# Blank-row filling of the expert row table moved from up-front strips to one run of rows behind each expert's last row, split between two DMA queues

A Trainium2 kernel in raw Bass, reviewed for correctness before it was run.

## The reference

~~~python
import numpy as np
import jax
import jax.numpy as jnp
def _softmax(x, axis=-1):
    return jax.nn.softmax(x, axis=axis)
def _gelu(x):
    return jax.nn.gelu(x, approximate=True)
def _silu(x):
    return jax.nn.silu(x)
def _sigmoid(x):
    return jax.nn.sigmoid(x)
def _layernorm(x, axis=-1, eps=1e-05):
    m = jnp.mean(x, axis=axis, keepdims=True)
    v = jnp.var(x, axis=axis, keepdims=True)
    return (x - m) / jnp.sqrt(v + eps)
def _scatter_add(tgt, idx, src, axis=0):
    return tgt.at[idx].add(src)
def _segment_sum(src, seg, n):
    return jax.ops.segment_sum(src, seg, n)
kernel_name = 'mk_seq_preln_d1_jaxref_r8_760494'
def setup_inputs(seed: int=0):
    np.random.seed(seed)
    _w = jnp.asarray
    def _L0_attn_setup():
        import jax, jax.numpy as jnp
        import numpy as np
        from jax import lax
        DIM = 256
        NK = 8
        NV = 16
        DK = 64
        DV = 64
        KCONV = 4
        KEY_DIM = NK * DK
        VAL_DIM = NV * DV
        CONV_DIM = 2 * KEY_DIM + VAL_DIM
        B = 1
        T = 256
        EPS = 1e-06
        def _l2norm(x, eps=1e-06):
            return x * lax.rsqrt(jnp.sum(x * x, -1, keepdims=True) + eps)
        def _gated_delta_rule(q, k, v, g, beta):
            def step(S, inp):
                q_t, k_t, v_t, g_t, b_t = inp
                S = S * jnp.exp(g_t)[..., None, None]
                pred = jnp.einsum('bhk,bhkv->bhv', k_t, S)
                delta = (v_t - pred) * b_t[..., None]
                S = S + k_t[..., None] * delta[..., None, :]
                o = jnp.einsum('bhk,bhkv->bhv', q_t, S)
                return (S, o)
            Bn, H, Tn, dk = q.shape
            dv = v.shape[-1]
            S0 = jnp.zeros((Bn, H, dk, dv), q.dtype)
            xs = (jnp.moveaxis(q, 2, 0), jnp.moveaxis(k, 2, 0), jnp.moveaxis(v, 2, 0), jnp.moveaxis(g, 2, 0), jnp.moveaxis(beta, 2, 0))
            _, out = lax.scan(step, S0, xs)
            return jnp.moveaxis(out, 0, 2)
        key = jax.random.key(seed)
        ks = jax.random.split(key, 8)
        s = 0.02
        return {'x': jax.random.normal(ks[0], (B, T, DIM), jnp.float32), 'W_qkv': jax.random.normal(ks[1], (CONV_DIM, DIM), jnp.float32) * s, 'W_z': jax.random.normal(ks[2], (VAL_DIM, DIM), jnp.float32) * s, 'W_b': jax.random.normal(ks[3], (NV, DIM), jnp.float32) * s, 'W_a': jax.random.normal(ks[4], (NV, DIM), jnp.float32) * s, 'W_out': jax.random.normal(ks[5], (DIM, VAL_DIM), jnp.float32) * s, 'conv_w': jax.random.normal(ks[6], (CONV_DIM, 1, KCONV), jnp.float32) * 0.5, 'dt_bias': jnp.ones((NV,), jnp.float32), 'A_log': jnp.log(jax.random.uniform(ks[7], (NV,), jnp.float32, 0.001, 16.0)), 'norm_weight': jnp.ones((DV,), jnp.float32)}
    _L0_attn_in = _L0_attn_setup()
    def _L0_ffn_setup():
        import jax, jax.numpy as jnp
        import numpy as np
        from jax import lax
        H = 256
        I = 128
        E = 32
        K = 4
        SH_I = 256
        EPS = 1e-06
        def _rmsnorm(x, w, eps=EPS):
            var = jnp.mean(jnp.square(x.astype(jnp.float32)), axis=-1, keepdims=True)
            return (x * lax.rsqrt(var + eps)).astype(x.dtype) * w
        key = jax.random.key(seed)
        ks = jax.random.split(key, 8)
        s = lambda d: 1.0 / np.sqrt(d)
        return {'x': jax.random.normal(ks[0], (2, 256, H), jnp.float32), 'norm_w': jnp.ones((H,), jnp.float32), 'router_w': jax.random.normal(ks[1], (E, H), jnp.float32) * s(H), 'w1': jax.random.normal(ks[2], (E, H, 2 * I), jnp.float32) * s(H), 'w2': jax.random.normal(ks[3], (E, I, H), jnp.float32) * s(I), 'sg': jax.random.normal(ks[4], (H, SH_I), jnp.float32) * s(H), 'su': jax.random.normal(ks[5], (H, SH_I), jnp.float32) * s(H), 'sd': jax.random.normal(ks[6], (SH_I, H), jnp.float32) * s(SH_I)}
    _L0_ffn_in = _L0_ffn_setup()
    _d = {'L0_attn_x': _L0_attn_in['x'], 'L0_attn_W_qkv': _L0_attn_in['W_qkv'], 'L0_attn_W_z': _L0_attn_in['W_z'], 'L0_attn_W_b': _L0_attn_in['W_b'], 'L0_attn_W_a': _L0_attn_in['W_a'], 'L0_attn_W_out': _L0_attn_in['W_out'], 'L0_attn_conv_w': _L0_attn_in['conv_w'], 'L0_attn_dt_bias': _L0_attn_in['dt_bias'], 'L0_attn_A_log': _L0_attn_in['A_log'], 'L0_attn_norm_weight': _L0_attn_in['norm_weight'], 'L0_ffn_norm_w': _L0_ffn_in['norm_w'], 'L0_ffn_router_w': _L0_ffn_in['router_w'], 'L0_ffn_w1': _L0_ffn_in['w1'], 'L0_ffn_w2': _L0_ffn_in['w2'], 'L0_ffn_sg': _L0_ffn_in['sg'], 'L0_ffn_su': _L0_ffn_in['su'], 'L0_ffn_sd': _L0_ffn_in['sd']}
    _x0 = _d['L0_attn_x']
    _d['L0_attn_x'] = jax.random.normal(jax.random.fold_in(jax.random.key(seed), 1), (1, 2048, 256), dtype=_x0.dtype)
    del _x0
    return _d
def reference(L0_attn_x, L0_attn_W_qkv, L0_attn_W_z, L0_attn_W_b, L0_attn_W_a, L0_attn_W_out, L0_attn_conv_w, L0_attn_dt_bias, L0_attn_A_log, L0_attn_norm_weight, L0_ffn_norm_w, L0_ffn_router_w, L0_ffn_w1, L0_ffn_w2, L0_ffn_sg, L0_ffn_su, L0_ffn_sd):
    def _L0_attn_ref(x, W_qkv, W_z, W_b, W_a, W_out, conv_w, dt_bias, A_log, norm_weight):
        import jax, jax.numpy as jnp
        import numpy as np
        from jax import lax
        DIM = 256
        NK = 8
        NV = 16
        DK = 64
        DV = 64
        KCONV = 4
        KEY_DIM = NK * DK
        VAL_DIM = NV * DV
        CONV_DIM = 2 * KEY_DIM + VAL_DIM
        B = 1
        T = 256
        EPS = 1e-06
        def _l2norm(x, eps=1e-06):
            return x * lax.rsqrt(jnp.sum(x * x, -1, keepdims=True) + eps)
        def _gated_delta_rule(q, k, v, g, beta):
            def step(S, inp):
                q_t, k_t, v_t, g_t, b_t = inp
                S = S * jnp.exp(g_t)[..., None, None]
                pred = jnp.einsum('bhk,bhkv->bhv', k_t, S)
                delta = (v_t - pred) * b_t[..., None]
                S = S + k_t[..., None] * delta[..., None, :]
                o = jnp.einsum('bhk,bhkv->bhv', q_t, S)
                return (S, o)
            Bn, H, Tn, dk = q.shape
            dv = v.shape[-1]
            S0 = jnp.zeros((Bn, H, dk, dv), q.dtype)
            xs = (jnp.moveaxis(q, 2, 0), jnp.moveaxis(k, 2, 0), jnp.moveaxis(v, 2, 0), jnp.moveaxis(g, 2, 0), jnp.moveaxis(beta, 2, 0))
            _, out = lax.scan(step, S0, xs)
            return jnp.moveaxis(out, 0, 2)
        Bx, Tx, _ = x.shape
        qkv = x @ W_qkv.T
        h = jnp.pad(qkv.transpose(0, 2, 1), ((0, 0), (0, 0), (KCONV - 1, 0)))
        h = lax.conv_general_dilated(h, conv_w, (1,), 'VALID', dimension_numbers=('NCH', 'OIH', 'NCH'), feature_group_count=CONV_DIM)
        qkv = jax.nn.silu(h).transpose(0, 2, 1)
        z = (x @ W_z.T).reshape(Bx, Tx, NV, DV)
        beta = jax.nn.sigmoid(x @ W_b.T)
        g = -jnp.exp(A_log) * jax.nn.softplus(x @ W_a.T + dt_bias)
        q, k, v = jnp.split(qkv, [KEY_DIM, 2 * KEY_DIM], axis=-1)
        q = q.reshape(Bx, Tx, NK, DK)
        k = k.reshape(Bx, Tx, NK, DK)
        v = v.reshape(Bx, Tx, NV, DV)
        r = NV // NK
        q = jnp.repeat(q, r, axis=2)
        k = jnp.repeat(k, r, axis=2)
        q = _l2norm(q.transpose(0, 2, 1, 3)) * DK ** (-0.5)
        k = _l2norm(k.transpose(0, 2, 1, 3))
        v = v.transpose(0, 2, 1, 3)
        y = _gated_delta_rule(q, k, v, g.transpose(0, 2, 1), beta.transpose(0, 2, 1))
        y = y.transpose(0, 2, 1, 3)
        yn = y * lax.rsqrt(jnp.mean(y * y, -1, keepdims=True) + EPS)
        yn = norm_weight * yn * jax.nn.silu(z)
        return yn.reshape(Bx, Tx, VAL_DIM) @ W_out.T
    def _L0_ffn_ref(x, norm_w, router_w, w1, w2, sg, su, sd):
        import jax, jax.numpy as jnp
        import numpy as np
        from jax import lax
        H = 256
        I = 128
        E = 32
        K = 4
        SH_I = 256
        EPS = 1e-06
        def _rmsnorm(x, w, eps=EPS):
            var = jnp.mean(jnp.square(x.astype(jnp.float32)), axis=-1, keepdims=True)
            return (x * lax.rsqrt(var + eps)).astype(x.dtype) * w
        B, S, _ = x.shape
        residual = x
        h = _rmsnorm(x, norm_w)
        flat = h.reshape(-1, H)
        T = flat.shape[0]
        logits = flat.astype(jnp.float32) @ router_w.T
        scores = jax.nn.softmax(logits, axis=-1)
        topk_w, topk_ids = lax.top_k(scores, K)
        topk_w = topk_w / jnp.sum(topk_w, axis=-1, keepdims=True)
        ids = topk_ids.reshape(-1)
        sort_idx = jnp.argsort(ids)
        tok_idx = sort_idx // K
        xs = jnp.take(flat, tok_idx, axis=0)
        group_sizes = jnp.bincount(ids, length=E).astype(jnp.int32)
        gu = lax.ragged_dot(xs, w1, group_sizes)
        g, u = jnp.split(gu, 2, axis=-1)
        act = jax.nn.silu(g) * u
        ys = lax.ragged_dot(act, w2, group_sizes)
        y = jnp.zeros((T * K, H), ys.dtype).at[sort_idx].set(ys)
        routed = jnp.sum(y.reshape(T, K, H) * topk_w[..., None].astype(ys.dtype), axis=1)
        shared = jax.nn.silu(flat @ sg) * (flat @ su) @ sd
        out = residual + (routed + shared).reshape(B, S, H)
        return out
    x = L0_attn_x
    x = x + _L0_attn_ref(_layernorm(x, axis=-1), L0_attn_W_qkv, L0_attn_W_z, L0_attn_W_b, L0_attn_W_a, L0_attn_W_out, L0_attn_conv_w, L0_attn_dt_bias, L0_attn_A_log, L0_attn_norm_weight)
    x = x + _L0_ffn_ref(_layernorm(x, axis=-1), L0_ffn_norm_w, L0_ffn_router_w, L0_ffn_w1, L0_ffn_w2, L0_ffn_sg, L0_ffn_su, L0_ffn_sd)
    return x
_drawn_inputs = setup_inputs
def setup_inputs(seed=0):
    import zlib
    import numpy as np
    out = dict(_drawn_inputs(seed))
    spreads = {'L0_attn_dt_bias': (1.0, 0.6),
     'L0_attn_norm_weight': (1.0, 0.6),
     'L0_ffn_norm_w': (1.0, 0.2)}
    factors = {'L0_attn_W_b': 5.438, 'L0_attn_W_a': 8.0}
    for name, (base, spread) in spreads.items():
        noise = np.random.default_rng([zlib.crc32(name.encode()), seed]).standard_normal(out[name].shape)
        drawn = base * np.exp(spread * noise) if base else spread * noise
        out[name] = jnp.asarray(drawn.astype(out[name].dtype))
    for name, factor in factors.items():
        out[name] = (out[name] * factor).astype(out[name].dtype)
    return out
~~~

## The kernel before

This version passed the check below.

Parts that the change does not touch are left out, as marked.

~~~python
from contextlib import ExitStack
import concourse.bass as bass
from concourse import mybir
F32 = mybir.dt.float32
I32 = mybir.dt.int32
U32 = mybir.dt.uint32
ACT = mybir.ActivationFunctionType
ALU = mybir.AluOpType
X = mybir.AxisListType.X
P = 128
T, DIM = 2048, 256
KD = DIM // P
NB = T // P
NP = NB // 2
NK, NV, DH = 8, 16, 64
C = 64
KT = NK // 2
KR = NV // 2
NC = T // C
H = C // 2
TAPS = 4
QKV = 2 * NK * DH + NV * DH
ZD = NV * DH
UT = ZD // P
W2 = 2 * P
WX = W2 + TAPS - 1
RP = min(P, NB * NV)
RG = NB * NV // RP
E, I, TOPK = 32, 128, 4
EV = E + 2
UNIT = KD * 2 * I + DIM
STRIDE = T + P
WIDE = DIM + 2
TILES = TOPK * T // P + E - 1
SLOTS = 16
AHEAD = 8
COUNTS_AT = 2 * SLOTS
ON_PE = (2, 3, 6, 7, 10, 11)
ON_DVE = tuple(b for b in range(0, T // P, 2) if b not in ON_PE)
LN_EPS, EPS = 1e-5, 1e-6
MAGIC = 0x5F3759DF
EL = 2 * (H - 1)
TURNS = 4
GROUPS = ((0, 2), (2, NB // 2), (NB // 2, NB)) if NB > 4 else ((0, 2), (2, NB))
SOON = max(NB - 4, 1)
TILE_ORDER = (4, 5, 6, 7, 0, 1, 2, 3) + tuple(range(8, 16))
ITEMS = [("shared", b) for b in range(NB)] + [("tile", j) for j in range(TILES)]
PAIR = 93.38
STEADY = {
    "dload": [(-48.4, 0), (-45.6, 1), (-41.7, 2), (-33.8, 3)],
    "nd": [(-36.7, 0), (27.1, 1), (30.8, 2), (35.3, 3)],
    "proj": [(-31.5, 0, 0), (-30.5, 0, 1), (-26, 1, 0), (-25, 1, 1), (-21.2, 2, 0), (-20.2, 2, 1), (-11.6, 3, 0), (-10.5, 3, 1),
          (-3.1, 4, 0), (-2, 4, 1), (-1, 5, 0), (0.1, 5, 1), (10.6, 6, 0), (11.6, 6, 1), (24, 7, 0), (25, 7, 1)],
    "xload": [(-30.4,)],
    "blank": [(-30.4,)],
    "mul": [(-29.2, 0, 0), (-28.8, 0, 1), (-23.7, 1, 0), (-23.3, 1, 1), (-18.9, 2, 0), (-18.5, 2, 1), (-9.3, 3, 0), (-8, 3, 1),
          (-0.2, 4, 0), (0.3, 4, 1), (1.3, 5, 0), (1.8, 5, 1), (12.8, 6, 0), (13.3, 6, 1), (26.2, 7, 0), (26.7, 7, 1)],
    "scan": [(-29.1, 0), (33.5, 1), (34.8, 2), (36.6, 3)],
    "tap": [(-25.7, 0), (-20.4, 1), (-17.6, 2), (-7.3, 3), (4, 4), (7.5, 5), (14, 6), (27.5, 7)],
    "silu": [(-22.7, 0), (-17.4, 1), (-4.6, 2), (-3.3, 3), (7, 4), (10.6, 5), (17.1, 6), (37.8, 7)],
    "ss": [(-6.7, 0), (8.5, 1)],
    "ssq": [(-4.4, 0), (12.2, 1)],
    "rpow": [(24.2, 0)],
    "kt": [(27.3, 0), (28.5, 1)],
# ... lines 65 to 112 left out
    "ht": [(179.6, 0), (222, 1)],
    "htb": [(180.3, 0), (222.6, 1)],
    "rt": [(183, 0), (223.7, 1)],
    "mx": [(183.8, 0), (224.6, 1)],
    "ex": [(184.8, 0), (225.3, 1)],
    "tk": [(186.7, 0), (227.3, 1)],
    "rank": [(193.8, 0), (231.9, 1)],
    "slot": [(197.1, 0), (234, 1)],
    "send": [(199.1, 0), (235.3, 1)],
    "blanks": [(199.2, 0), (235.3, 1)],
}
END_0 = {
    "dload": [(-48.4, 0), (-45.6, 1), (-41.7, 2), (-33.8, 3)],
    "nd": [(-36.7, 0), (27.1, 1), (30.8, 2), (35.3, 3)],
    "proj": [(-31.5, 0, 0), (-30.5, 0, 1), (-26, 1, 0), (-25, 1, 1), (-21.2, 2, 0), (-20.2, 2, 1), (-11.6, 3, 0), (-10.5, 3, 1),
          (-3.1, 4, 0), (-2, 4, 1), (-1, 5, 0), (0.1, 5, 1), (10.6, 6, 0), (11.6, 6, 1), (24, 7, 0), (25, 7, 1)],
    "xload": [(-30.4,)],
    "blank": [(-30.4,)],
    "mul": [(-29.2, 0, 0), (-28.8, 0, 1), (-23.7, 1, 0), (-23.3, 1, 1), (-18.9, 2, 0), (-18.5, 2, 1), (-9.3, 3, 0), (-8, 3, 1),
          (-0.2, 4, 0), (0.3, 4, 1), (1.3, 5, 0), (1.8, 5, 1), (12.8, 6, 0), (13.3, 6, 1), (26.2, 7, 0), (26.7, 7, 1)],
    "scan": [(-29.1, 0), (33.5, 1), (34.8, 2), (36.6, 3)],
    "tap": [(-25.7, 0), (-20.4, 1), (-17.6, 2), (-7.3, 3), (4, 4), (7.5, 5), (14, 6), (27.5, 7)],
    "silu": [(-22.7, 0), (-17.4, 1), (-4.6, 2), (-3.3, 3), (7, 4), (10.6, 5), (17.1, 6), (37.8, 7)],
    "ss": [(-6.7, 0), (8.5, 1)],
    "ssq": [(-4.4, 0), (12.2, 1)],
    "rpow": [(24.2, 0)],
    "kt": [(27.3, 0), (28.5, 1)],
# ... lines 140 to 187 left out
    "ht": [(177.6, 0), (223.1, 1)],
    "htb": [(178.2, 0), (223.9, 1)],
    "rt": [(178.8, 0), (226.3, 1)],
    "mx": [(180.2, 0), (227.2, 1)],
    "ex": [(180.9, 0), (227.9, 1)],
    "tk": [(182.9, 0), (229.9, 1)],
    "rank": [(185.6, 0), (232.7, 1)],
    "slot": [(187.6, 0), (233.7, 1)],
    "send": [(188.9, 0), (235, 1)],
    "blanks": [(189, 0), (235.1, 1)],
}
END_1 = {
    "dload": [(-48.4, 0), (-45.6, 1), (-41.7, 2), (-33.8, 3)],
    "nd": [(-36.7, 0), (27.1, 1), (30.8, 2), (35.3, 3)],
    "proj": [(-31.5, 0, 0), (-30.5, 0, 1), (-26, 1, 0), (-25, 1, 1), (-21.2, 2, 0), (-20.2, 2, 1), (-11.6, 3, 0), (-10.5, 3, 1),
          (-3.1, 4, 0), (-2, 4, 1), (-1, 5, 0), (0.1, 5, 1), (10.6, 6, 0), (11.6, 6, 1), (24, 7, 0), (25, 7, 1)],
    "xload": [(-30.4,)],
    "blank": [(-30.4,)],
    "mul": [(-29.2, 0, 0), (-28.8, 0, 1), (-23.7, 1, 0), (-23.3, 1, 1), (-18.9, 2, 0), (-18.5, 2, 1), (-9.3, 3, 0), (-8, 3, 1),
          (-0.2, 4, 0), (0.3, 4, 1), (1.3, 5, 0), (1.8, 5, 1), (12.8, 6, 0), (13.3, 6, 1), (26.2, 7, 0), (26.7, 7, 1)],
    "scan": [(-29.1, 0), (33.5, 1), (34.8, 2), (36.6, 3)],
    "tap": [(-25.7, 0), (-20.4, 1), (-17.6, 2), (-7.3, 3), (4, 4), (7.5, 5), (14, 6), (27.5, 7)],
    "silu": [(-22.7, 0), (-17.4, 1), (-4.6, 2), (-3.3, 3), (7, 4), (10.6, 5), (17.1, 6), (37.8, 7)],
    "ss": [(-6.7, 0), (8.5, 1)],
    "ssq": [(-4.4, 0), (12.2, 1)],
    "rpow": [(24.2, 0)],
    "kt": [(27.3, 0), (28.5, 1)],
# ... lines 215 to 262 left out
    "ht": [(165.9, 0), (188.9, 1)],
    "htb": [(166.9, 0), (190, 1)],
    "rt": [(167.5, 0), (190.5, 1)],
    "mx": [(169, 0), (192, 1)],
    "ex": [(169.7, 0), (192.7, 1)],
    "tk": [(171.7, 0), (194.7, 1)],
    "rank": [(174.3, 0), (197.4, 1)],
    "slot": [(176.1, 0), (199.2, 1)],
    "send": [(177.5, 0), (200.5, 1)],
    "blanks": [(177.5, 0), (200.5, 1)],
}
ENDING = [END_0, END_1]
PER_CHUNK = ("kqs", "ebload", "ktb", "v", "ks", "qs", "r", "sd", "u", "up", "ue", "ku", "su", "au", "oe")
PER_BLOCK = ("osq", "nin", "npow", "yn", "yt", "yg", "op", "x2", "xin", "lnp", "xn", "rmp", "hh", "base", "hr", "ht", "htb", "rt", "mx", "ex",
             "tk", "rank", "slot", "send", "blanks")
FILL = ("nin", "yn", "op", "x2", "xn", "hh", "rt", "mx", "tk", "rank", "slot")
def opening():
    out = [("norm", 0), ("turnx", 0)] + [("proj", 0, s, i) for s in range(2) for i in range(2)]
    for g in range(1, len(GROUPS)):
        out += [("norm", g), ("turnx", g)]
        if g == 1:
            out += [("mul", 0, s, i) for s in range(2) for i in range(2)]
    return out + [(name, 0, s) for s in range(2) for name in ("tap", "sum", "silu")] + [("gate", 0)]
GATES = [(("tap", 0, 2), [("gate", 1)]),
# ... lines 287 to 289 left out
HELD = {item: cause for c in range(4) for item, cause in (
    (("dload", 1, c), ("nt", 0, c)), (("scan", 1, c), ("dload", 1, c)), (("nd", 1, c), ("scan", 1, c - 2))) if cause[2] >= 0}
def schedule():
# ... lines 293 to 313 left out
    for item in first:
# ... lines 315 to 321 left out
                out.append(("late", 0))
        if item == ("tc", NP - 1):
            out.append(("early", 0))
        if not before and item[0] in FILL and item[1] >= NB - 2 and step < SOON:
            out.append(("experts", step))
            step += 1
    out += [("lists", 0), ("experts", step), ("rows", 0), ("experts", step + 1), ("table", 0)]
    return out + [("experts", n) for n in range(step + 2, len(ITEMS) + 2)]
SCHEDULE = schedule()
BLANKS = {item: t for t, item in enumerate([item for item in SCHEDULE if item[0] in ("blank", "blanks")][:NB + 1])}
AFTER_SUM = {"ht": "htb_in", "rt": "rt_in", "rank": "rank_in"}
def freed_by(name, p=0, *ix):
    if name == "proj":
        return [("tap", 6 * (8 * p + ix[0]) + 5 + ix[1])]
    if name == "ss":
        return [("ssq_out", 2 * p + ix[0] + 1)]
    if name == "kt":
        return [("kn_out", 2 * p + ix[0] + 1)]
    if name == "kb":
# ... lines 341 to 362 left out
TURN, LAST = banks_in_turn()
# ... lines 364 to 373 left out
def gated_delta_moe(nc, x, w_qkv, w_z, w_ab, w_out, conv_w, dt_bias, a_log, head_w, ffn_w, w_router, w12, out):
    ctx = ExitStack()
    with ctx:
        def sem(name):
            return ctx.enter_context(nc.semaphore(name))
        def sb(name, *dims, dt=F32):
            t = ctx.enter_context(nc.sbuf_tensor(name, [P] + list(dims), dt))
            return t[(slice(None),) * (len(dims) + 1)]
        def region(name, size):
            whole, used = sb(name, size), [0]
            def carve(*dims):
# ... lines 385 to 391 left out
                return a.rearrange(f"p ({' '.join(names)}) -> p {' '.join(names)}", **dict(zip(names, dims))) if len(dims) > 1 else a
            def rewind(at=0):
                used[0] = at
            def here():
                return used[0]
            return whole, carve, rewind, here
        base = nc.dram_tensor("base", (T, DIM), F32).ap()
        slotted = nc.dram_tensor("slotted", (E * STRIDE + P, WIDE), F32).ap()
        picked = nc.dram_tensor("picked", (TOPK * T, DIM), F32).ap()
        xtd = nc.dram_tensor("xtd", (KD, P, T + TAPS - 1), F32).ap()
        htd = nc.dram_tensor("htd", (KD, P, T), F32).ap()
        tab = nc.dram_tensor("tab", (2, NC * KR, P), F32).ap()
# ... lines 404 to 496 left out
        row = sb("row", 3, DIM)
        hr = sb("hr", TOPK, WIDE)
        htb = sb("htb", KD, P)
        rt = sb("rt", 3, E)
        idx = sb("idx", 8, dt=U32)
        hot = sb("hot", TOPK, E)
        cnt = sb("cnt", 6, E)
        cnti = sb("cnti", 2, E, dt=I32)
        slotf = sb("slotf", TOPK)
        slots = sb("slots", TOPK, dt=U32)
        dest = sb("dest", TOPK)
        blank = sb("blank", WIDE)
        lane = sb("lane", 8)
        table = sb("table", 2, P, dt=I32)
        iota = sb("iota", E)
        expert_at = sb("expert_at", E)
        ps = [ctx.enter_context(nc.psum_tensor(f"ps{n}", [P, 512], F32)) for n in range(8)]
        banks = [t[:, :] for t in ps]
        W = banks[0:TURNS]
        W3, KS, QS, UR = banks[TURNS:8]
        KU = UR
        O, U = (KS, QS), (UR, W[3])
        by_rank = slotted[0:E * STRIDE, :].rearrange("(e r) w -> r e w", e=E)
        s_in, s_wq, s_w, s_pool, s_vch = (sem(n) for n in ("inputs_loaded", "projection_loaded", "weights_loaded", "pool_steps", "vector_steps"))
        s_x0 = [sem(f"x_loaded_{g}") for g in range(len(GROUPS))]
        s_xt = [sem(f"xt_loaded_{k}") for k in range(3)]
        s_d = [sem(f"decay_loaded_{k}") for k in range(4)]
        s_eb = [sem(f"key_decay_loaded_{k}") for k in range(2)]
        s_ew = [sem(f"experts_loaded_{k}") for k in range(2)]
        s_x = [sem(f"tile_rows_in_{k}") for k in range(SLOTS)]
        s_y = [sem(f"tile_rows_sent_{k}") for k in range(SLOTS)]
        s_f = [sem(f"picked_in_{k}") for k in range(NB // 2)]
        s_o = [sem(f"out_stored_{k}") for k in range(2)]
        s_late = [sem(f"results_in_{k}") for k in range(2)]
        S = {n: sem(n) for n in (
# ... lines 532 to 544 left out
        def conv_to(p, s_):
            if s_ < 4:
                return kqn[:, p % 2, s_ // 2, 2 * (s_ % 2):2 * (s_ % 2) + 2, :]
            return vraw[:, p % 2, 2 * (s_ - 4):2 * (s_ - 3), :]
        def by_head(ap):
            return ap.rearrange("p (kr d) -> p kr d", kr=KR)
        block = ctx.enter_context(nc.Block())
        @block.sync
        def _(sp):
# ... lines 554 to 566 left out
            sp.wait_ge(S["consts"], 2)
            sp.dma_start(slotted[E * STRIDE:E * STRIDE + P, :], blank).then_inc(S["blank_sent"], 16)
            sp.wait_ge(S["xt_out"], NB // 2)
            for k in range(KD):
                sp.dma_start(xtd[k, :, TAPS - 1:T + TAPS - 1], xts[:, k, :]).then_inc(S["xt_stored"], 16)
# ... lines 572 to 620 left out
                lo, hi = parts[k][0] * UNIT, parts[k][1] * UNIT
                sp.dma_start(arena[:, lo:hi], w12[:, lo:hi]).then_inc(s_ew[k], 16)
            def load_results(k, lo, hi):
                sp.wait_ge(S["base_stored"], 16 * hi)
                sp.wait_ge(S["ht_stored"], 16 * hi)
                sp.dma_start(hts[:, :, lo * P:hi * P], htd[:, :, lo * P:hi * P].rearrange("k p t -> p k t")).then_inc(s_late[k], 16)
                sp.dma_start(acc[:, lo:hi, :], base[lo * P:hi * P, :].rearrange("(b p) d -> p b d", p=P)).then_inc(s_late[k], 16)
            for item in SCHEDULE:
                stage(*item)
            sp.wait_ge(S["table_out"], 1)
            sp.wait_ge(S["sent"], 16 * TOPK * NB)
            sp.wait_ge(S["blank_sent"], 16 * (NB + 2))
            sent_rows = []
            for j in range(TILES):
                if j % AHEAD == 0:
                    n = min(AHEAD, TILES - j)
                    rows_at = nc.values_load_multi_w_load_instructions(
                        table[0:1, 0, j:j + n], engines=(mybir.EngineType.SP,), min_val=0, max_val=E * STRIDE,
                        skip_runtime_bounds_check_because="the lists are cut off at the last blank rows on the chip")[1]
                if COUNTS_AT <= j < COUNTS_AT + SLOTS:
                    k = j - COUNTS_AT
                    sent_rows.append(sp.value_load(table[0:1, 0, P - SLOTS + k:P - SLOTS + k + 1], min_val=16 * (TOPK * T // P // SLOTS),
                                                   max_val=16 * ((TILES - 1) // SLOTS + 1)))
                wait(sp, s_y[j % SLOTS], 16 * (j // SLOTS))
                sp.dma_start(xrow[:, j % SLOTS, :], slotted[bass.ds(rows_at[j % AHEAD], P), :]).then_inc(s_x[j % SLOTS], 16)
            for k in range(SLOTS):
                sp.wait_ge(s_y[k], sent_rows[k])
            rows = picked.rearrange("(b p k) d -> p b k d", k=TOPK, b=NB)
            for b in range(0, NB, 2):
                sp.dma_start(fin[:, b:b + 2, :, :], rows[:, b:b + 2, :, :]).then_inc(s_f[b // 2], 16)
            for i, b in enumerate(ON_DVE):
                sp.wait_ge(S["fin_dve"], i + 1)
# ... lines 653 to 659 left out
        def _(pool):
            g = nc.gpsimd
            steps = [0]
            def build(ins):
                steps[0] += 1
                ins.then_inc(s_pool, 1)
                pool.wait_ge(s_pool, steps[0])
            def keep(ap, pattern, base_, mult, op=ALU.is_ge, fill=0.0):
                build(g.affine_select(out=ap, in_=ap, pattern=pattern, compare_op=op, fill=fill, base=base_, channel_multiplier=mult))
            build(g.memset(ident, 0.0))
# ... lines 670 to 699 left out
            build(g.memset(blank, 0.0))
            g.memset(blank[:, DIM + 1:DIM + 2], 1.0).then_inc(S["consts"], 1)
            def power(out_, in_, name):
                g.tensor_tensor(out_, in_, mhalf[:, 0:in_.shape[1]], ALU.pow).then_inc(S[name], 1)
            def reset(p):
                wait(pool, S["xt_turned"], 2 * p)
                pool.wait_ge(S["lx_out"], max(p, 1))
                flat = tl.rearrange("p a b -> p (a b)")
                g.memset(flat, 0.0).then_inc(S["tl_out"], 1)
                pool.wait_ge(S["tl_out"], 2 * p + 1)
                g.memset(flat[:, 0:H * H:H + 1], 1.0).then_inc(S["tl_out"], 1)
            def stage(name, *ix):
                if name == "rpow":
                    p, kind = ix
                    pool.wait_ge(S["ssq_out"], 2 * p + 1)
                    wait(pool, S["yn_out"], 2 * (p - 3))
                    power(rn[:, p % 4, 0:16], rin, "rn_out")
                if name == "nd":
                    p, c = ix
                    n = 4 * p + c
                    wait(pool, S["scan_out"], n - 1)
                    pool.wait_ge(S["ndb_out"], 1)
                    g.tensor_tensor(nd[:, n % 2, :].rearrange("p (h i) -> p h i", h=KR), delta.rearrange("p (h i) -> p h i", h=KR),
                                    nbeta[:, n, :].unsqueeze(2).broadcast_to([P, KR, C]), ALU.mult).then_inc(S["nd_out"], 1)
                if name == "el" and not at_edge(ix[0]):
                    p, j = ix
# ... lines 726 to 728 left out
                    if j == 0:
                        pool.wait_ge(S["lx_out"], p + 1)
                        wait(pool, S["merge_out"], 4 * p)
                        pool.wait_ge(S["tl_out"], 2 * p + 2)
                    else:
                        pool.wait_ge(S["el"], step)
                    g.tensor_tensor(t, nl[:, j + 1:H, j:j + 1].broadcast_to([P, rows, cols]),
                                    tl[:, j:j + 1, 0:cols].broadcast_to([P, rows, cols]), ALU.mult).then_inc(S["el"], 1)
                    pool.wait_ge(S["el"], step + 1)
                    g.tensor_tensor(tl[:, j + 1:H, 0:cols], tl[:, j + 1:H, 0:cols], t, ALU.add).then_inc(S["el"], 1)
                if name == "tl" and ix[0] + 1 < NP:
# ... lines 740 to 742 left out
                if name == "kqs":
                    n, = ix
                    p, lo = n // 4, C * (n % 4)
                    pool.wait_ge(s_eb[n % 2], 32 * (n // 2 + 1))
                    pool.wait_ge(S["ke_out"], n // 2 + 1)
                    pool.wait_ge(S["silu_out"], 8 * p + 4)
                    wait(pool, S["qs_mm"], n - 1)
                    for kind in range(2):
                        g.tensor_tensor(kqs[:, n % 2, kind, :, :].rearrange("p (kt r) t -> p kt r t", r=2),
                                        kqn[:, p % 2, kind, :, lo:lo + C].unsqueeze(2).broadcast_to([P, KT, 2, C]),
                                        eb[n % 2].rearrange("p (kt r) t -> p kt r t", r=2), ALU.mult).then_inc(S["kqs_out"], 1)
                if name == "sd":
                    n, = ix
                    pool.wait_ge(S["ks_mm"], n + 1)
                    pool.wait_ge(S["qs_mm"], n + 1)
                    wait(pool, S["s_out"], n)
                    pool.wait_ge(S["sum_exp"], 4)
                    g.tensor_tensor(state, state, ec[:, n, :].unsqueeze(2).broadcast_to([P, KR, DH]), ALU.mult).then_inc(S["sd_out"], 1)
                if name == "npow":
                    b, = ix
                    pool.wait_ge(S["nin_out"], b + 1)
                    power(nrm[:, 1, :], nrm[:, 0, :], "npow_out")
                if name == "lnp":
                    b, = ix
                    pool.wait_ge(S["norm_in"], 2 * b + 1)
                    power(small[:, 18, 0:1], small[:, 19, 0:1], "norm_pow")
                if name == "rmp":
                    b, = ix
                    pool.wait_ge(S["norm_in"], 2 * b + 2)
                    power(small[:, 20, 0:1], small[:, 21, 0:1], "norm_pow")
                if name == "send":
                    b, = ix
                    pool.wait_ge(S["slot_out"], b + 1)
                    pool.wait_ge(S["hr_out"], b + 1)
                    pool.wait_ge(S["blank_sent"], 16 * (b + 2))
                    for k in range(TOPK):
                        g.indirect_dma_start(out=slotted, out_offset=bass.IndirectOffsetOnAxis(ap=slots[:, k:k + 1], axis=0),
                                             in_=hr[:, k, :], in_offset=None).then_inc(S["sent"], 16)
                if name == "experts":
                    experts(*ix)
            def experts(n):
                if n < 2 or ITEMS[n - 2][0] != "tile":
                    return
                j = ITEMS[n - 2][1]
                pool.wait_ge(S["y_done"], n - 1)
                to = xrow[:, j % SLOTS, DIM + 1:DIM + 2].bitcast(U32)
                g.indirect_dma_start(out=picked, out_offset=bass.IndirectOffsetOnAxis(ap=to, axis=0), in_=yrow(j),
                                     in_offset=None, bounds_check=TOPK * T - 1, oob_is_err=False).then_inc(s_y[j % SLOTS], 16)
            for item in SCHEDULE:
                stage(*item)
        @block.scalar
        def _(act):
# ... lines 795 to 809 left out
            def gate(step):
# ... lines 811 to 820 left out
                if step == 2:
# ... lines 822 to 824 left out
                    for to, total in zip((ge[:, 1, :], ndb.rearrange("p n h -> p (n h)"), ec.rearrange("p n h -> p (n h)")), sums):
                        a.activation(to, total, ACT.Exp).then_inc(S["sum_exp"], 1)
                if step == 3:
                    act.wait_ge(S["gate_mm"], 3)
                    for q in range(2):
                        a.activation(rows8[0:RP, q, :, :], UR[0:RP, 2 * P * q:2 * P * q + RG * P].rearrange(
                            "p (g t) -> p g t", g=RG), ACT.Copy).then_inc(S["tab_out"], 1)
            def stage(name, *ix):
                if name == "norm":
                    norm(*ix)
                if name == "turnx":
                    transposed(*ix)
                if name == "gate":
                    gate(*ix)
                if (name, *ix) in BLANKS:
                    t = BLANKS[name, *ix]
                    act.wait_ge(S["blank_sent"], 16 * (t + 1))
                    act.dma_start(by_rank[t * P:(t + 1) * P, :, :],
                                  blank.unsqueeze(1).broadcast_to([P, E, WIDE])).then_inc(S["blank_sent"], 16)
                if name == "mul":
                    p, s_, i = ix
                    f = 8 * p + s_
                    act.wait_ge(s_wq, 32)
                    act.wait_ge(S["proj_mm"], 2 * f + i + 1)
                    wait(act, S["silu_out"], f - 1)
                    u, from_ = TILE_ORDER[2 * s_ + i], bank_of("proj", p, s_, i)
                    a.activation(ca[:, f % 2, i, :], from_[:, 0:W2], ACT.Copy, scale=cw[:, u, 0:1]).then_inc(S["mul_out"], 1)
                if name == "silu":
# ... lines 853 to 931 left out
                if name == "hr":
                    b, = ix
                    act.wait_ge(S["h_out"], b + 1)
                    wait(act, S["sent"], 16 * TOPK * b)
                    a.activation(hr[:, 1:TOPK, 0:DIM], hr[:, 0:1, 0:DIM].broadcast_to([P, TOPK - 1, DIM]), ACT.Copy).then_inc(S["hr_out"], 1)
                if name == "htb":
                    b, = ix
# ... lines 939 to 976 left out
        def _(dve):
# ... lines 978 to 1006 left out
            def gate(step):
                if step == 0:
# ... lines 1009 to 1011 left out
                    done(v.tensor_scalar(zn, za, -1.0, None, ALU.mult))
                    v.tensor_tensor(zn, zn, za, ALU.min).then_inc(S["gate_dve"], 1)
                    done(v.tensor_scalar(beta, gb[:, 1, :, :], 0.5, 0.5, ALU.mult, ALU.add))
                    v.tensor_scalar(nbeta, beta, -1.0, None, ALU.mult)
                    dve.wait_ge(S["gate_act"], 1)
                    done(v.tensor_scalar(alg, alg, -1.0, None, ALU.mult))
                if step == 1:
                    dve.wait_ge(S["gate_act"], 4)
                    done(v.scalar_tensor_tensor(out=za, in0=za, scalar=0.0, in1=pt[:, 2, :, :], op0=ALU.max, op1=ALU.add))
                    v.tensor_tensor(gb[:, 0, :, :], za, alg.unsqueeze(1).broadcast_to([P, NC, KR]), ALU.mult).then_inc(S["gate_dve"], 1)
                if step == 2:
                    dve.wait_ge(S["consts"], 2)
                    dve.wait_ge(S["sum_exp"], 2)
                    v.tensor_scalar(ge[:, 0, :], ge[:, 0, :], notfirst, None, ALU.mult).then_inc(S["gate_dve"], 1)
                    dve.wait_ge(S["sum_exp"], 4)
                    v.tensor_tensor(ndb, ndb, nbeta, ALU.mult).then_inc(S["ndb_out"], 1)
                    dve.wait_ge(S["ndb_out"], 1)
                if step == 3:
                    dve.wait_ge(s_w, 80)
                    done(v.tensor_scalar(hw, hw, 1.0, None, ALU.mult))
                    v.tensor_scalar(wo, wo, hw, None, ALU.mult).then_inc(S["wo_out"], 1)
            x2, xn, bs = (row[:, k, :] for k in range(3))
            running, mine, ranks, tile_count, upto, after = (cnt[:, k, :] for k in range(6))
# ... lines 1035 to 1039 left out
            def stage(name, *ix):
# ... lines 1041 to 1056 left out
                if name == "ssq":
                    p, kind = ix
                    dve.wait_ge(S["ss_mm"], 2 * p + kind + 1)
                    if kind == 0:
                        wait(dve, S["rn_out"], p)
                        v.tensor_scalar(rin, bank_of("ss", p, kind)[:, 0:16], EPS, None, ALU.add).then_inc(S["ssq_out"], 1)
                    else:
                        wait(dve, S["nin_out"], 2 * (p - 3))
                        v.tensor_scalar(rn[:, p % 4, 16:32], bank_of("ss", p, kind)[:, 0:16], EPS, EPS * DH, ALU.add,
                                        ALU.mult).then_inc(S["ssq_out"], 1)
                if name == "kn":
# ... lines 1068 to 1072 left out
                    v.tensor_tensor(ktok[:, b % 4, :, :, :].rearrange("p e kt d -> p (e kt) d"),
                                    bank_of("kt", p, s_).rearrange("p (h d) -> p h d", h=NK),
                                    rn[:, p % 4, 8 * s_:8 * s_ + 8].unsqueeze(2).broadcast_to([P, NK, DH]), ALU.mult).then_inc(S["kn_out"], 1)
                if name == "scan":
                    p, c = ix
# ... lines 1078 to 1081 left out
                if name == "nt":
# ... lines 1083 to 1092 left out
                    v.tensor_tensor(at[:, n % 6, :, :].rearrange("p (kt r) i -> p kt r i", r=2),
                                    kq[:, :, 1, :].unsqueeze(2).broadcast_to([P, KT, 2, C]), d, ALU.mult).then_inc(S["at_out"], 1)
                if name == "lx":
                    p, = ix
# ... lines 1097 to 1099 left out
                if name == "el" and at_edge(ix[0]):
# ... lines 1101 to 1110 left out
                    v.tensor_tensor(t, nl[:, j + 1:H, j:j + 1].broadcast_to([P, rows, cols]),
                                    tl[:, j:j + 1, 0:cols].broadcast_to([P, rows, cols]), ALU.mult).then_inc(S["el"], 1)
                    dve.wait_ge(S["el"], step + 1)
                    v.tensor_tensor(tl[:, j + 1:H, 0:cols], tl[:, j + 1:H, 0:cols], t, ALU.add).then_inc(S["el"], 1)
# ... lines 1115 to 1119 left out
                if name == "up":
                    n, = ix
                    dve.wait_ge(S["u_mm"], n + 1)
                    v.tensor_tensor(rr, by_head(UR), ndb[:, n, :].unsqueeze(2).broadcast_to([P, KR, DH]), ALU.mult).then_inc(S["up_out"], 1)
                if name == "su":
                    n, = ix
# ... lines 1126 to 1150 left out
            def tail(name, *ix):
                if name == "x2":
# ... lines 1153 to 1158 left out
                    done(v.bn_aggr(small[:, 17, 0:2], small[:, 16, 0:6]))
                    v.tensor_scalar(v1, var_, LN_EPS, None, ALU.add).then_inc(S["norm_in"], 1)
                if name == "xn":
                    t, = ix
# ... lines 1163 to 1166 left out
                if name == "hh":
                    t, = ix
                    dve.wait_ge(S["norm_pow"], 2 * t + 2)
                    wait(dve, S["sent"], 16 * TOPK * t)
                    wait(dve, S["hr_out"], t)
                    v.scalar_tensor_tensor(out=hr[:, 0, 0:DIM], in0=xn, scalar=r2, in1=fw, op0=ALU.mult, op1=ALU.mult).then_inc(S["h_out"], 1)
                    wait(dve, S["base_stored"], 16 * t)
                    v.tensor_tensor(bs, x2, xn, ALU.add).then_inc(S["base_out"], 1)
                if name == "mx":
# ... lines 1176 to 1178 left out
                    done(v.tensor_reduce(mx, lg, X, ALU.max))
                    v.tensor_scalar(mx, mx, -1.0, None, ALU.mult).then_inc(S["rt_in"], 1)
                if name == "tk":
                    t, = ix
# ... lines 1183 to 1194 left out
                    v.tensor_copy(hr.bitcast(U32)[:, :, DIM + 1], dest)
                    v.tensor_reduce(mine, hot.rearrange("p k e -> p e k"), X, ALU.add).then_inc(S["hot_out"], 1)
                if name == "slot":
                    t, = ix
                    dve.wait_ge(S["rank_mm"], NB + 1 if t == NB - 1 else t + 1)
                    v.tensor_tensor(ranks, bank_of("rank", t)[:, 0:E], expert_at, ALU.add).then_inc(S["rank_in"], 1)
                    dve.wait_ge(S["rank_in"], t + 1)
                    v.tensor_tensor(running, running, mine, ALU.add)
                    done(v.tensor_tensor(hot, hot, ranks.unsqueeze(1).broadcast_to([P, TOPK, E]), ALU.mult))
                    done(v.tensor_reduce(slotf, hot, X, ALU.add))
                    v.tensor_copy(slots, slotf).then_inc(S["slot_out"], 1)
                if name == "lists":
                    spread_tiles()
                if name == "table":
                    dve.wait_ge(S["rows_t"], 1)
                    done(v.tensor_copy(table[0:1, :, :], W3[0:1, 2 * P:4 * P].rearrange("p (k j) -> p k j", k=2)))
                    v.tensor_scalar(table[0:1, 0, P - SLOTS:P], cnti[0:1, 1, 0:SLOTS], 16.0, None, ALU.mult).then_inc(S["table_out"], 1)
                if name == "experts":
                    experts(*ix)
            def spread_tiles():
                total = W3[:, E:2 * E]
                me, of, ahead, row_at, w_at, t_at = (lane[:, k:k + 1] for k in range(6))
                done(v.tensor_scalar(cnti[:, 0, :], total, float(P - 1), None, ALU.add))
                done(v.tensor_scalar(cnti[:, 1, :], cnti[:, 0, :], 7, None, ALU.logical_shift_right))
                done(v.tensor_copy(tile_count, cnti[:, 1, :]))
                done(v.tensor_tensor_scan(upto, ones[:, 0:E], tile_count, 0.0, ALU.mult, ALU.add))
                back, sent_rows = cnt[:, 3, 0:SLOTS], cnti[:, 0, 0:SLOTS]
                done(v.tensor_scalar(after, upto, me, None, ALU.is_le))
                v.tensor_reduce(of, after, X, ALU.add)
                done(v.tensor_tensor(tile_count, tile_count, after, ALU.mult))
                done(v.tensor_reduce(ahead, tile_count, X, ALU.add))
                done(v.tensor_tensor(row_at, me, ahead, ALU.subtract))
                v.tensor_scalar(w_at, of, float(E - 1), float(UNIT), ALU.min, ALU.mult)
                done(v.tensor_scalar(t_at, of, float(STRIDE), None, ALU.mult))
                done(v.scalar_tensor_tensor(out=row_at, in0=row_at, scalar=float(P), in1=t_at, op0=ALU.mult, op1=ALU.add))
                v.tensor_scalar(w_at, w_at, float((EV - E) * UNIT), None, ALU.add)
                v.tensor_scalar(row_at, row_at, float(E * STRIDE), None, ALU.min).then_inc(S["rows_out"], 1)
                done(v.tensor_scalar(back, iota[:, 0:SLOTS], -1.0, upto[:, E - 1:E], ALU.mult, ALU.add))
                done(v.tensor_scalar(sent_rows, back, float(SLOTS - 1), None, ALU.add))
# ... lines 1234 to 1262 left out
        def _(pe):
# ... lines 1264 to 1275 left out
            def gate(step):
                if step == 0:
                    pe.wait_ge(S["xt_out"], NB // 2)
                    pe.wait_ge(s_in, 48)
                    for n in range(NC):
# ... lines 1281 to 1451 left out
            def tail(name, *ix):
# ... lines 1453 to 1486 left out
                if name == "rt":
# ... lines 1488 to 1492 left out
                    ins.then_inc(S["rt_mm"], 1)
                if name == "rank":
                    b, = ix
                    pe.wait_ge(S["hot_out"], b + 1)
                    to = turn(name, *ix)
                    mm(to[:, 0:E], before_me, cnt[:, 1, :], start=True, stop=False)
                    mm(to[:, 0:E], ones, cnt[:, 0, :], start=False, stop=True).then_inc(S["rank_mm"], 1)
                    if b == NB - 1:
                        mm(W3[:, E:2 * E], ones, cnt[:, 1, :], start=True, stop=False)
                        mm(W3[:, E:2 * E], ones, cnt[:, 0, :], start=False, stop=True).then_inc(S["rank_mm"], 1)
                if name == "rows":
                    pe.wait_ge(S["rows_out"], 1)
                    tr(W3[0:1, 2 * P:3 * P], lane[:, 3:4], ident)
                    tr(W3[0:1, 3 * P:4 * P], lane[:, 4:5], ident).then_inc(S["rows_t"], 1)
                if name == "experts":
                    experts(*ix)
            units = arena.rearrange("p (n w) -> p n w", n=EV)
            weights_at = {}
            def load_weights_at(j):
                n = min(AHEAD, TILES - j)
                weights_at.update(zip(range(j, j + n), nc.values_load_multi_w_load_instructions(
                    table[0:1, 1, j:j + n], engines=(mybir.EngineType.PE,), min_val=0, max_val=(EV - 1) * UNIT,
                    skip_runtime_bounds_check_because="the lists hold whole units up to the last one")[1]))
            def experts(n):
                if n + 1 < len(ITEMS) and ITEMS[n + 1][0] == "tile":
# ... lines 1518 to 1573 left out
            for item in SCHEDULE:
                stage(*item)
            pe.wait_ge(S["y_done"], NB)
            for i, b in enumerate(ON_PE):
                to = O[i % 2][:, 0:DIM]
# ... lines 1579 to 1584 left out
def kernel(L0_attn_x, L0_attn_W_qkv, L0_attn_W_z, L0_attn_W_b, L0_attn_W_a, L0_attn_W_out, L0_attn_conv_w, L0_attn_dt_bias,
# ... lines 1586 to 1589 left out
    def ktiles(w):
        w = np.asarray(w)
        return np.ascontiguousarray(w.reshape(w.shape[0] // P, P, w.shape[1]).transpose(1, 0, 2))
    def rows(w):
        w = np.asarray(w).reshape(-1)
        return np.ascontiguousarray(np.broadcast_to(w, (P, w.shape[0])))
# ... lines 1596 to 1602 left out
    arrays = {
# ... lines 1604 to 1611 left out
        "head_w": np.ascontiguousarray(np.tile(np.asarray(L0_attn_norm_weight), 2).reshape(P, 1)),
# ... lines 1613 to 1619 left out
    aps = [nc.dram_tensor(f"in_{n}", a.shape, F32, kind="ExternalInput").ap() for n, a in arrays.items()]
    out = nc.dram_tensor("out", (T, DIM), F32, kind="ExternalOutput").ap()
# ... lines 1622 to 1625 left out
~~~

## The change

The row table `slotted` gives every expert `STRIDE` rows, and the tile loads read whole tiles of `P` rows, so the rows after an expert's last token must hold blanks. The earlier version blanked every row of every expert in 17 strips. This version waits until the counts are known and writes only the `P` rows behind each expert's last token. Experts 0 to 11 are filled by indirect DMAs on the Pool queue and experts 12 to 31 by register-addressed DMAs on the SP queue.

~~~diff
--- before.py
+++ after.py
@@ -33,8 +33,9 @@
 WIDE = DIM + 2
 TILES = TOPK * T // P + E - 1
 SLOTS = 16
 AHEAD = 8
+GAPS_ON_POOL = 12
 COUNTS_AT = 2 * SLOTS
 ON_PE = (2, 3, 6, 7, 10, 11)
 ON_DVE = tuple(b for b in range(0, T // P, 2) if b not in ON_PE)
 LN_EPS, EPS = 1e-5, 1e-6
@@ -51,9 +52,8 @@
     "nd": [(-36.7, 0), (27.1, 1), (30.8, 2), (35.3, 3)],
     "proj": [(-31.5, 0, 0), (-30.5, 0, 1), (-26, 1, 0), (-25, 1, 1), (-21.2, 2, 0), (-20.2, 2, 1), (-11.6, 3, 0), (-10.5, 3, 1),
           (-3.1, 4, 0), (-2, 4, 1), (-1, 5, 0), (0.1, 5, 1), (10.6, 6, 0), (11.6, 6, 1), (24, 7, 0), (25, 7, 1)],
     "xload": [(-30.4,)],
-    "blank": [(-30.4,)],
     "mul": [(-29.2, 0, 0), (-28.8, 0, 1), (-23.7, 1, 0), (-23.3, 1, 1), (-18.9, 2, 0), (-18.5, 2, 1), (-9.3, 3, 0), (-8, 3, 1),
           (-0.2, 4, 0), (0.3, 4, 1), (1.3, 5, 0), (1.8, 5, 1), (12.8, 6, 0), (13.3, 6, 1), (26.2, 7, 0), (26.7, 7, 1)],
     "scan": [(-29.1, 0), (33.5, 1), (34.8, 2), (36.6, 3)],
     "tap": [(-25.7, 0), (-20.4, 1), (-17.6, 2), (-7.3, 3), (4, 4), (7.5, 5), (14, 6), (27.5, 7)],
@@ -118,17 +118,15 @@
     "tk": [(186.7, 0), (227.3, 1)],
     "rank": [(193.8, 0), (231.9, 1)],
     "slot": [(197.1, 0), (234, 1)],
     "send": [(199.1, 0), (235.3, 1)],
-    "blanks": [(199.2, 0), (235.3, 1)],
 }
 END_0 = {
     "dload": [(-48.4, 0), (-45.6, 1), (-41.7, 2), (-33.8, 3)],
     "nd": [(-36.7, 0), (27.1, 1), (30.8, 2), (35.3, 3)],
     "proj": [(-31.5, 0, 0), (-30.5, 0, 1), (-26, 1, 0), (-25, 1, 1), (-21.2, 2, 0), (-20.2, 2, 1), (-11.6, 3, 0), (-10.5, 3, 1),
           (-3.1, 4, 0), (-2, 4, 1), (-1, 5, 0), (0.1, 5, 1), (10.6, 6, 0), (11.6, 6, 1), (24, 7, 0), (25, 7, 1)],
     "xload": [(-30.4,)],
-    "blank": [(-30.4,)],
     "mul": [(-29.2, 0, 0), (-28.8, 0, 1), (-23.7, 1, 0), (-23.3, 1, 1), (-18.9, 2, 0), (-18.5, 2, 1), (-9.3, 3, 0), (-8, 3, 1),
           (-0.2, 4, 0), (0.3, 4, 1), (1.3, 5, 0), (1.8, 5, 1), (12.8, 6, 0), (13.3, 6, 1), (26.2, 7, 0), (26.7, 7, 1)],
     "scan": [(-29.1, 0), (33.5, 1), (34.8, 2), (36.6, 3)],
     "tap": [(-25.7, 0), (-20.4, 1), (-17.6, 2), (-7.3, 3), (4, 4), (7.5, 5), (14, 6), (27.5, 7)],
@@ -193,17 +191,15 @@
     "tk": [(182.9, 0), (229.9, 1)],
     "rank": [(185.6, 0), (232.7, 1)],
     "slot": [(187.6, 0), (233.7, 1)],
     "send": [(188.9, 0), (235, 1)],
-    "blanks": [(189, 0), (235.1, 1)],
 }
 END_1 = {
     "dload": [(-48.4, 0), (-45.6, 1), (-41.7, 2), (-33.8, 3)],
     "nd": [(-36.7, 0), (27.1, 1), (30.8, 2), (35.3, 3)],
     "proj": [(-31.5, 0, 0), (-30.5, 0, 1), (-26, 1, 0), (-25, 1, 1), (-21.2, 2, 0), (-20.2, 2, 1), (-11.6, 3, 0), (-10.5, 3, 1),
           (-3.1, 4, 0), (-2, 4, 1), (-1, 5, 0), (0.1, 5, 1), (10.6, 6, 0), (11.6, 6, 1), (24, 7, 0), (25, 7, 1)],
     "xload": [(-30.4,)],
-    "blank": [(-30.4,)],
     "mul": [(-29.2, 0, 0), (-28.8, 0, 1), (-23.7, 1, 0), (-23.3, 1, 1), (-18.9, 2, 0), (-18.5, 2, 1), (-9.3, 3, 0), (-8, 3, 1),
           (-0.2, 4, 0), (0.3, 4, 1), (1.3, 5, 0), (1.8, 5, 1), (12.8, 6, 0), (13.3, 6, 1), (26.2, 7, 0), (26.7, 7, 1)],
     "scan": [(-29.1, 0), (33.5, 1), (34.8, 2), (36.6, 3)],
     "tap": [(-25.7, 0), (-20.4, 1), (-17.6, 2), (-7.3, 3), (4, 4), (7.5, 5), (14, 6), (27.5, 7)],
@@ -268,14 +264,13 @@
     "tk": [(171.7, 0), (194.7, 1)],
     "rank": [(174.3, 0), (197.4, 1)],
     "slot": [(176.1, 0), (199.2, 1)],
     "send": [(177.5, 0), (200.5, 1)],
-    "blanks": [(177.5, 0), (200.5, 1)],
 }
 ENDING = [END_0, END_1]
 PER_CHUNK = ("kqs", "ebload", "ktb", "v", "ks", "qs", "r", "sd", "u", "up", "ue", "ku", "su", "au", "oe")
 PER_BLOCK = ("osq", "nin", "npow", "yn", "yt", "yg", "op", "x2", "xin", "lnp", "xn", "rmp", "hh", "base", "hr", "ht", "htb", "rt", "mx", "ex",
-             "tk", "rank", "slot", "send", "blanks")
+             "tk", "rank", "slot", "send")
 FILL = ("nin", "yn", "op", "x2", "xn", "hh", "rt", "mx", "tk", "rank", "slot")
 def opening():
     out = [("norm", 0), ("turnx", 0)] + [("proj", 0, s, i) for s in range(2) for i in range(2)]
     for g in range(1, len(GROUPS)):
@@ -327,9 +322,8 @@
             step += 1
     out += [("lists", 0), ("experts", step), ("rows", 0), ("experts", step + 1), ("table", 0)]
     return out + [("experts", n) for n in range(step + 2, len(ITEMS) + 2)]
 SCHEDULE = schedule()
-BLANKS = {item: t for t, item in enumerate([item for item in SCHEDULE if item[0] in ("blank", "blanks")][:NB + 1])}
 AFTER_SUM = {"ht": "htb_in", "rt": "rt_in", "rank": "rank_in"}
 def freed_by(name, p=0, *ix):
     if name == "proj":
         return [("tap", 6 * (8 * p + ix[0]) + 5 + ix[1])]
@@ -506,8 +500,10 @@
         slots = sb("slots", TOPK, dt=U32)
         dest = sb("dest", TOPK)
         blank = sb("blank", WIDE)
         lane = sb("lane", 8)
+        gap_at = sb("gap_at", E, dt=U32)
+        gap_first = sb("gap_first", E, dt=I32)
         table = sb("table", 2, P, dt=I32)
         iota = sb("iota", E)
         expert_at = sb("expert_at", E)
         ps = [ctx.enter_context(nc.psum_tensor(f"ps{n}", [P, 512], F32)) for n in range(8)]
@@ -515,9 +511,8 @@
         W = banks[0:TURNS]
         W3, KS, QS, UR = banks[TURNS:8]
         KU = UR
         O, U = (KS, QS), (UR, W[3])
-        by_rank = slotted[0:E * STRIDE, :].rearrange("(e r) w -> r e w", e=E)
         s_in, s_wq, s_w, s_pool, s_vch = (sem(n) for n in ("inputs_loaded", "projection_loaded", "weights_loaded", "pool_steps", "vector_steps"))
         s_x0 = [sem(f"x_loaded_{g}") for g in range(len(GROUPS))]
         s_xt = [sem(f"xt_loaded_{k}") for k in range(3)]
         s_d = [sem(f"decay_loaded_{k}") for k in range(4)]
@@ -626,11 +621,19 @@
                 sp.dma_start(hts[:, :, lo * P:hi * P], htd[:, :, lo * P:hi * P].rearrange("k p t -> p k t")).then_inc(s_late[k], 16)
                 sp.dma_start(acc[:, lo:hi, :], base[lo * P:hi * P, :].rearrange("(b p) d -> p b d", p=P)).then_inc(s_late[k], 16)
             for item in SCHEDULE:
                 stage(*item)
+            sp.wait_ge(S["rows_out"], 1)
+            for e in range(GAPS_ON_POOL, E):
+                k = (e - GAPS_ON_POOL) % AHEAD
+                if k == 0:
+                    gaps = nc.values_load_multi_w_load_instructions(
+                        gap_first[0:1, e:min(e + AHEAD, E)], engines=(mybir.EngineType.SP,), min_val=0, max_val=E * STRIDE - P,
+                        skip_runtime_bounds_check_because="an expert has at most T rows of its STRIDE")[1]
+                sp.dma_start(slotted[bass.ds(gaps[k], P), :], blank).then_inc(S["blank_sent"], 16)
             sp.wait_ge(S["table_out"], 1)
-            sp.wait_ge(S["sent"], 16 * TOPK * NB)
-            sp.wait_ge(S["blank_sent"], 16 * (NB + 2))
+            sp.wait_ge(S["sent"], 16 * (TOPK * NB + GAPS_ON_POOL))
+            sp.wait_ge(S["blank_sent"], 16 * (1 + E - GAPS_ON_POOL))
             sent_rows = []
             for j in range(TILES):
                 if j % AHEAD == 0:
                     n = min(AHEAD, TILES - j)
@@ -773,12 +776,16 @@
                 if name == "send":
                     b, = ix
                     pool.wait_ge(S["slot_out"], b + 1)
                     pool.wait_ge(S["hr_out"], b + 1)
-                    pool.wait_ge(S["blank_sent"], 16 * (b + 2))
                     for k in range(TOPK):
                         g.indirect_dma_start(out=slotted, out_offset=bass.IndirectOffsetOnAxis(ap=slots[:, k:k + 1], axis=0),
                                              in_=hr[:, k, :], in_offset=None).then_inc(S["sent"], 16)
+                if name == "lists":
+                    pool.wait_ge(S["rows_out"], 1)
+                    for e in range(GAPS_ON_POOL):
+                        g.indirect_dma_start(out=slotted, out_offset=bass.IndirectOffsetOnAxis(ap=gap_at[:, e:e + 1], axis=0),
+                                             in_=blank, in_offset=None).then_inc(S["sent"], 16)
                 if name == "experts":
                     experts(*ix)
             def experts(n):
                 if n < 2 or ITEMS[n - 2][0] != "tile":
@@ -835,13 +842,8 @@
                 if name == "turnx":
                     transposed(*ix)
                 if name == "gate":
                     gate(*ix)
-                if (name, *ix) in BLANKS:
-                    t = BLANKS[name, *ix]
-                    act.wait_ge(S["blank_sent"], 16 * (t + 1))
-                    act.dma_start(by_rank[t * P:(t + 1) * P, :, :],
-                                  blank.unsqueeze(1).broadcast_to([P, E, WIDE])).then_inc(S["blank_sent"], 16)
                 if name == "mul":
                     p, s_, i = ix
                     f = 8 * p + s_
                     act.wait_ge(s_wq, 32)
@@ -1213,8 +1215,11 @@
                     experts(*ix)
             def spread_tiles():
                 total = W3[:, E:2 * E]
                 me, of, ahead, row_at, w_at, t_at = (lane[:, k:k + 1] for k in range(6))
+                v.tensor_tensor(gap_first, total, expert_at, ALU.add)
+                done(v.scalar_tensor_tensor(out=hot[:, 0, :], in0=total, scalar=me, in1=expert_at, op0=ALU.add, op1=ALU.add))
+                v.tensor_copy(gap_at, hot[:, 0, :]).then_inc(S["rows_out"], 1)
                 done(v.tensor_scalar(cnti[:, 0, :], total, float(P - 1), None, ALU.add))
                 done(v.tensor_scalar(cnti[:, 1, :], cnti[:, 0, :], 7, None, ALU.logical_shift_right))
                 done(v.tensor_copy(tile_count, cnti[:, 1, :]))
                 done(v.tensor_tensor_scan(upto, ones[:, 0:E], tile_count, 0.0, ALU.mult, ALU.add))
@@ -1500,9 +1505,9 @@
                     if b == NB - 1:
                         mm(W3[:, E:2 * E], ones, cnt[:, 1, :], start=True, stop=False)
                         mm(W3[:, E:2 * E], ones, cnt[:, 0, :], start=False, stop=True).then_inc(S["rank_mm"], 1)
                 if name == "rows":
-                    pe.wait_ge(S["rows_out"], 1)
+                    pe.wait_ge(S["rows_out"], 2)
                     tr(W3[0:1, 2 * P:3 * P], lane[:, 3:4], ident)
                     tr(W3[0:1, 3 * P:4 * P], lane[:, 4:5], ident).then_inc(S["rows_t"], 1)
                 if name == "experts":
                     experts(*ix)
~~~

## The check

The check is the build for the chip, then a run in the instruction-level simulator with its race detector on. The run must end, and the outputs must be finite and agree with the reference within bounds. The ways it can end:

A. it passes
B. a data race: two accesses to the same memory (SBUF, PSUM or DRAM) that nothing orders, a PSUM bank conflict among them
C. a semaphore race: a wait that different increments can meet, or an increment or clear that is not ordered with a wait and can change what the wait sees
D. deadlock or hang: instructions wait on each other for ever, whether the build finds the cycle, the simulator stops, or the run times out
E. NaN or inf turns up in an output or on the way
F. wrong values: finite, but they differ from the reference by more than the check allows
G. a read of memory that was never written or still holds another tile's data, or an access out of bounds
H. the build refuses the kernel: no space, an operand or instruction that the hardware rules do not allow, or a check of the builder such as low-precision accumulation
I. the chip stops the program with an error

## The review, before the run

**Coverage of the rows that are read.** An expert with `total` rows gets `(total + 127) >> 7` tiles from `e*STRIDE`, so the last row read is at most `total + 126`. The gap covers `total` to `total + 127`. An expert with no rows gets no tile. Tiles past the end are clamped to `E*STRIDE`, and SP still blanks those `P` rows early. With `total <= T` a gap ends at or before `e*STRIDE + T + P`, the start of the next expert, so no gap touches another expert's rows.

**Base of the gap.** `gap_first` is `total + expert_at`. This needs `expert_at` to be `e*STRIDE` and `before_me` to count strictly earlier tokens. Both constants are built in lines not shown. The tile base `of*STRIDE` and the limit `max_val=E*STRIDE - P` (31·2176 + 2048) agree with it. An inclusive count with `e*STRIDE - 1` would overwrite a last row, but nothing suggests one.

**Order on Vector.** `slot` of block 15 waits for `rank_mm` at `NB + 1`, so `total` in W3 is complete. The write to `hot[:, 0, :]` follows the finished reduction of `hot`. It is closed by `done` before `tensor_copy(gap_at, ...)`. `gap_first` has no increment of its own, but Vector completes in order and a later instruction increments `rows_out`. The old code relied on the same pattern for `w_at` before `row_at`. Each instruction has at most one PSUM tensor input.

**`rows_out`.** Vector increments it first after `gap_at` and then after `row_at`. Pool and SP wait for 1. PE now waits for 2 before it transposes `lane` into W3. All reads of `total` are earlier than the second increment, so W3 has no bank conflict there. No shown wait still expects the old numbering.

**`sent`.** There are 4·16 = 64 row sends and 12 gap sends, so the total is 16·76 = 1216. SP waits for `16 * (TOPK * NB + GAPS_ON_POOL)`, which is exactly that. The earlier waits in `hr` and `hh` reach at most 960. `send` of block 15 needs `hr_out` at 16, so those waits are over before any gap send can count.

**`blank_sent`.** There is one early DMA and 20 gap DMAs, 336 in all. SP waits for `16 * (1 + E - GAPS_ON_POOL)` = 336. The removed ACT strips and the removed wait in `send` were its other shown users.

**Reads of `blank`.** Pool never waits for `consts` itself. Vector waited for `consts` at 2 in gate step 2, long before `rows_out`, and Pool waits for `rows_out`. That chain orders the last memset before Pool's DMA.

**Writes to `slotted` in flight together.** Gap DMAs on SP, gap DMAs on Pool and the sends of block 15 are not ordered among themselves. Their rows are disjoint at run time. The old version already had strips for later ranks unordered with indirect sends, and four unordered sends per block. New here is a write at a register address, so a detector that widened it to the whole range would object. This place deserves the least trust.

**Indices and registers.** The SP groups start at e = 12, 20 and 28 with lengths 8, 8 and 4, and `k` restarts with each. `gap_first` is int32 and is read from partition 0, as `table` is. The later tile loop needs more live registers than this one.

**Deadlock.** In `SCHEDULE`, `lists` follows every `send`. Pool's `experts` before that point handle only shared items and return at once. Vector's `lists` needs only `rank_mm`, so neither new wait closes a cycle.

**Leftovers.** `by_rank` and `BLANKS` have no remaining shown user, and the schedule tables and `PER_BLOCK` drop the names together. Two new tiles cost 256 bytes per partition. Values up to about 70,000 are exact in fp32.

A 86%, B 5%, C 1%, D 1%, E 1%, F 2%, G 1%, H 3%, I 0%.

Forecast: A

## The result

The version passed the check. It also gave the right result on a Trainium2 chip.

## Which parts matter

Each of these was run through the same check:

- the change without its part at lines 630 to 781 (from `sp.wait_ge(S["table_out"], 1)`) of the kernel before: deadlocked ("DeadlockException: Deadlock detected! / simulate(): machine quiescent with 7 timeline(s) still parked — deadlock: /   core 0 I-11127: parked on SemWait { wait: SyncWait { sync_type: semaphore, id: 179, ant_name: Some("tap"), wait_mode: sem_ge_imm, wait_value: Some(143), wait_reg: None }, receive_overhead_ns: 12 }")

## Why

**What the run with a part left out shows.** That run keeps the rest of the change. It loses SP's gap loop, the new totals on `sent` and `blank_sent`, Pool's `lists` branch, and the deletion of `pool.wait_ge(S["blank_sent"], 16 * (b + 2))` in `send`. It deadlocked.

On Pool, `send` of block 0 then waits for `blank_sent` at 32. The only increment left among the lines shown is SP's early write of `slotted[E * STRIDE:E * STRIDE + P, :]`, placed before SP's `SCHEDULE` loop and worth 16. ACT's strips, which came between and supplied the rest, are gone. Pool therefore waits for an increment that no engine issues.

Vector's `hh` and ACT's `hr` of block 1 need `sent` at 64, which only that `send` supplies. The printed waiter, `tap` at 143, matches `freed_by("proj", ...)` for 6·23 + 5, pair 2, side 7, index 0. `STEADY` puts that tap at 27.5 + 2·93.38 = 214.3, after pair 0's first `send` at 199.1, so it reads as a consequence. The links between Pool and `tap` are in lines left out.

Keeping only the old wait while adding the SP gap loop would also close a cycle. The gap loop waits for `rows_out`. Vector raises that in `lists`, after every `slot`, and Vector's `hh` of block 1 waits for Pool's `send`. That version was not run.

**Why `send` needs no blanks first.** The old strips covered rows that tokens later overwrote, so order mattered. Now expert e's tokens fill ranks 0 to total − 1, and its gap fills total to total + 127. The tiles read at most total + 126. The writes are disjoint and every row read is written. `STRIDE = T + P` keeps a gap inside its expert even when total is T. A gap shorter than `P` − 1 rows could leave unwritten rows in the last tile (not run).

**Why blank rows reach nothing.** `g.memset(blank[:, DIM + 1:DIM + 2], 1.0)` puts the bit pattern of 1.0 in the target column. Read as U32 it far exceeds `bounds_check=TOPK * T - 1`, so the row is dropped.

**`rows_out`.** Vector raises it after `gap_at` and again after `row_at`. `pe.wait_ge(S["rows_out"], 2)` holds PE until `lane` and all reads of `total` in W3 are finished. Left at 1, PE could transpose `lane` early and write W3 while Vector still reads it (not run).

**Totals.** `sent` receives 64 row sends and 12 gap sends, 1216 in all. `blank_sent` receives 21 DMAs, 336 in all. SP waits for exactly these before the first tile load. The Trainium skill, on DMA, says that only the full 16 of a DMA means that its data has landed, and that DMAs in flight on one semaphore can fill each other's count. The old 288 on `blank_sent` could be met with gap data still in flight (not run).

The smaller waits on `sent` in `hr` and `hh` are also full counts of what has been issued then, because the next `send` needs that block's `hr_out`.

**Not settled.** The left-out run removes several edits together, so it does not weigh the SP loop, the totals or the Pool branch separately. The construction of `expert_at` and `before_me` is in lines left out; the pass with correct values supports both. How the race detector treats register-addressed writes is known only from its having accepted these.

## On a chip

This version also gave the right result on a Trainium2 chip. The Trainium skill, on DMA, says that nothing orders DMAs across the 16 engines except completion semaphores; the code waits for the full 1216 and 336 before it reads the rows. Nothing shown says how many chip runs or which other token distributions were tried.

## The review in hindsight

The forecast of A was right. Two steps decided it. The coverage argument sets the last row read, `total + 126`, against a gap reaching `total + 127`. The exact totals for `sent` (16·76 = 1216) and `blank_sent` (336) match SP's waits. The move of PE's wait to 2 was also closed correctly, through the reads of `total` in W3.

The review's least trusted place, unordered writes to `slotted` including register-addressed ones, turned out to be accepted by the detector.

The deadlock part ("neither new wait closes a cycle") was right for the version as changed, but it does not weigh the removed wait. The wait removed from `send` is mentioned merely as one of the "other shown users" of `blank_sent`. Its removal was essential: with the ACT strips gone, block 0 would wait for 32 while only 16 could arrive. The run with that part left out deadlocked. Counting the remaining `blank_sent` increments before the first `send` would have shown this from the code.

## What to carry to other kernels

When the producer of a semaphore is removed or moved later, recount the increments that remain before every wait on it, starting with the earliest wait in code order. The run that kept the old wait without its producers deadlocked, and the printed waiter named a different semaphore. When many DMAs share one semaphore, a wait on it that is to cover them all must be for the total of all that were issued, since the Trainium skill says smaller values do not tell which bytes have landed.
